# A change to a kernel

A Trainium2 kernel in raw Bass. Each change is traced through the code before it is run; then its result is given, and at the end why.

## The inputs

From the reference program:

~~~python
kernel_name = 'mk_xattn_ffn_d4_seqx_r4_557b29'
~~~

The reference program's inputs, by name, type and shape:

~~~text
x: float32 [4, 512, 256]
ctx_1024: float32 [4, 512, 256]
mask_BxSxS2_ff0: float32 [4, 512, 512]
L0_xattn_Wq: float32 [256, 256]
L0_xattn_Wk: float32 [256, 256]
L0_xattn_Wv: float32 [256, 256]
L0_xattn_Wo: float32 [256, 256]
L0_ffn_attention_mask: float32 [4, 1, 1024, 1024]
L0_ffn_position_ids: int32 [4, 1024]
L0_ffn_router_w: float32 [256, 1]
L0_ffn_router_b: float32 [1]
L0_ffn_wq: float32 [256, 256]
L0_ffn_wk: float32 [256, 256]
L0_ffn_wv: float32 [256, 256]
L0_ffn_wo: float32 [256, 256]
L0_ffn_w1: float32 [256, 1024]
L0_ffn_w2: float32 [1024, 256]
L0_ffn_ln1: float32 [256]
L0_ffn_ln2: float32 [256]
L1_ffn_clip_x: float32 [1]
L1_ffn_clip_down: float32 [1]
L1_ffn_w_gate: float32 [704, 256]
L1_ffn_w_up: float32 [704, 256]
L1_ffn_w_down: float32 [256, 704]
L2_xattn_Wq: float32 [256, 256]
L2_xattn_bq: float32 [256]
L2_xattn_Wk: float32 [256, 256]
L2_xattn_bk: float32 [256]
L2_xattn_Wv: float32 [256, 256]
L2_xattn_bv: float32 [256]
L2_xattn_Wo: float32 [256, 256]
L2_xattn_bo: float32 [256]
L2_ffn_w_router: float32 [8, 256]
L2_ffn_w1_stack: float32 [8, 256, 256]
L2_ffn_w2_stack: float32 [8, 256, 256]
L2_ffn_ws1: float32 [512, 256]
L2_ffn_ws2: float32 [256, 512]
L3_xattn_ln_g: float32 [256]
L3_xattn_ln_b: float32 [256]
L3_xattn_cln_g: float32 [256]
L3_xattn_cln_b: float32 [256]
L3_xattn_Wq: float32 [256, 1024]
L3_xattn_Wkv: float32 [256, 128]
L3_xattn_Wout: float32 [1024, 256]
L3_xattn_W1: float32 [256, 2048]
L3_xattn_W2: float32 [1024, 256]
L3_ffn_gate_w: float32 [8, 256]
L3_ffn_w1: float32 [8, 256, 704]
L3_ffn_w2: float32 [8, 704, 256]
L3_ffn_w3: float32 [8, 256, 704]
~~~

## The kernel

This version passes the check below. Parts that the changes do not touch are left out, as marked.

~~~python
from contextlib import ExitStack
import concourse.bass as bass
from concourse import mybir
ALU = mybir.AluOpType
ACT = mybir.ActivationFunctionType
AX = mybir.AxisListType.X
F32 = mybir.dt.float32
F16 = mybir.dt.float16
BF16 = mybir.dt.bfloat16
I32 = mybir.dt.int32
P = 128
B = 4
S = 512
D = 256
TT = S // P
DC = D // P
NEG = -3.0e38
ROUND = 12582912.0
class Stage:
    def __init__(self, core, name):
        self.core, self.nc, self.name, self.ctx = core, core.nc, name, ExitStack()
        self.sems = []
# ... lines 23 to 29 left out
    def sb(self, name, shape, dt=F32):
        return self.ctx.enter_context(self.nc.sbuf_tensor(f"{self.name}_{name}", shape, dt))
    def sem(self, name):
        self.sems.append(self.nc.alloc_semaphore(f"{self.name}_{name}"))
        return self.sems[-1]
    def block(self):
        return self.ctx.enter_context(self.nc.Block())
class Chain:
    def __init__(self, eng, sem, base=0):
        self.eng, self.sem, self.base, self.n = eng, sem, base, 0
    def __call__(self, ins):
        self.n += 1
        ins.then_inc(self.sem, 1)
        self.eng.wait_ge(self.sem, self.base + self.n)
class Steps:
    def __init__(self, sem, names):
        assert len(set(names)) == len(names)
        self.sem, self.names, self.next = sem, names, 0
# ... lines 48 to 55 left out
    def __init__(self, st, tag="", eps=1e-5):
        self.st, self.nc, self.core, self.eps = st, st.nc, st.core, eps
        self.bn = st.sb(f"bn{tag}", [P, TT, 6])
        self.mv = st.sb(f"mv{tag}", [P, TT, 2])
        self.var = st.sb(f"var{tag}", [P, TT])
        self.rstd = st.sb(f"rstd{tag}", [P, TT])
        self.stats = st.sem(f"norm{tag}_stats")
        self.rstd_ready = st.sem(f"norm{tag}_rstd")
    def vector(self, dve, it, src, dst, done):
        for part in self.parts(dve, it, src, dst, done):
            part()
    def parts(self, dve, it, src, dst, done):
        link = Chain(dve, self.stats, it * self.LINKS)
# ... lines 69 to 74 left out
        dve.nop(nofuse=True)
# ... lines 76 to 92 left out
    def __init__(self, nc, ctx, dram):
        self.nc, self.dram = nc, dram
        self.x = ctx.enter_context(nc.sbuf_tensor("x_sb", [P, B * TT, D], F32))
        self.ident = ctx.enter_context(nc.sbuf_tensor("ident", [P, P], F32))
        self.neg_half = ctx.enter_context(nc.sbuf_tensor("neg_half", [P, 8], F32))
        self.ps = ctx.enter_context(nc.psum_tensor("ps", [P, 8, S], F32))
# ... lines 99 to 116 left out
        last = nc.tensor.transpose(core.ps[:, bank, j * P:(j + 1) * P], src[:, j, c * P:(c + 1) * P], core.ident[:])
    last.then_inc(inc, 1)
def sigmoid_attention_stage(core):
    nc, dram = core.nc, core.dram
    HG = 4
    UNITS = HG * TT * 2
    SLOTS = 3
    LATE = 2
    RING = DC + 3 * HG + HG + TT
    HALF = 16
    with Stage(core, "l0x") as st:
# ... lines 128 to 251 left out
        def _(dve):
# ... lines 253 to 256 left out
            with dve.Fori(0, B) as b:
                ring, full, his = [0], [0], [0]
                def take():
                    ring[0] += 1
                    full[0] += 1
                    dve.wait_ge(ring_full, b * (RING - HG) + full[0])
                    return ring_bank(ring[0] - 1)
# ... lines 264 to 280 left out
                def rows(g):
# ... lines 282 to 300 left out
def mixture_of_depths_stage(core):
    nc, dram = core.nc, core.dram
    K = S // 8
    HALF = 64
    T2 = 2
    H, HD = 16, 16
    HG, STRIP = 4, 32
    F = 1024
    FT = F // P
    NA = D + 2
    with Stage(core, "l0f") as st:
# ... lines 312 to 332 left out
        hT = st.sb("hT", [P, DC, T2 * P])
        ln1, ln2 = st.sb("ln1", [P, DC]), st.sb("ln2", [P, DC])
        wq, wk, wv, wo = (st.sb(n, [P, DC, D]) for n in ("wq", "wk", "wv", "wo"))
        w1 = st.sb("w1", [P, DC, F])
        w2 = st.sb("w2", [P, FT, D])
# ... lines 338 to 353 left out
        order = st.sem("vector_order")
# ... lines 355 to 564 left out
            ve_s.done(V.tensor_scalar(work[:], work[:], -1.0, None, ALU.add), "slots")
# ... lines 566 to 681 left out
    nc, dram = core.nc, core.dram
# ... lines 683 to 768 left out
                ve_s.done(V.tensor_copy(xnT[:], ps[:, 6:8, :]), "xT")
# ... lines 770 to 787 left out
def quantised_ffn_stage(core):
    nc, dram = core.nc, core.dram
    F = 704
    FT = -(-F // P)
    rows = [min(P, F - f * P) for f in range(FT)]
    QMAX = 127.0
    SLOTS = 3
    with Stage(core, "l1f") as st:
        norm = Norm(st)
        xn = st.sb("xn", [P, B * TT, D])
        hT = st.sb("hT", [P, FT, B * S])
        hq = st.sb("hq", [P, FT, S], BF16)
        silu = st.sb("silu", [P, SLOTS, S])
# ... lines 801 to 806 left out
        wraw = {n: st.sb(f"{n}_raw", [P, FT, D]) for n in ("gate", "up")}
        wraw["down"] = st.sb("down_raw", [P, DC, F])
        wmax = {n: st.sb(f"{n}_max", [P, DC if n == "down" else FT]) for n in wraw}
        winv = {n: st.sb(f"{n}_inv", [P, DC if n == "down" else FT]) for n in wraw}
        wlev = {n: st.sb(f"{n}_levels", list(wraw[n].shape), BF16) for n in wraw}
        wT = {n: st.sb(f"{n}T", [P, DC, F] if n != "down" else [P, FT, D], BF16) for n in wraw}
# ... lines 813 to 818 left out
        own, whole, scale, inv = (st.sb(n, [P, 2]) for n in ("own", "whole", "scale", "inv"))
        part = st.sb("part", [P, TT, D])
        small_in, weights_in = st.sem("small_in"), st.sem("weights_in")
        xn_ready, max_ready, order = st.sem("xn_ready"), st.sem("max_ready"), st.sem("vector_order")
# ... lines 823 to 827 left out
        xq_ready, xT_full, xT_ready = st.sem("xq_ready"), st.sem("xT_full"), st.sem("xT_ready")
        both_full, silu_ready, hidden_ready = st.sem("gate_up_full"), st.sem("silu_ready"), st.sem("hidden_ready")
        hq_ready, down_full, rows_out = st.sem("hq_ready"), st.sem("down_full"), st.sem("rows_out")
# ... lines 831 to 854 left out
        def _(act):
            act.wait_ge(small_in, 32)
            nc.scalar.activation(ratio[:], clip[:], ACT.Sigmoid).then_inc(act_ratio, 1)
            with act.Fori(0, B) as b:
                for f, m in enumerate(rows):
                    act.wait_ge(both_full, b * FT + f + 1)
                    act.wait_ge(hidden_ready, b * FT + max(f + 1, SLOTS))
                    nc.scalar.activation(silu[0:m, f % SLOTS, :], core.ps[0:m, 2 * (f % SLOTS), :], ACT.Silu,
                                         scale=gate_scale[0:m, f:f + 1]).then_inc(silu_ready, 1)
# ... lines 864 to 904 left out
                        last = nc.tensor.matmul(ps[:, 6 + j % 2, 0:D], hq[0:m, f, j * P:(j + 1) * P], wT["down"][0:m, f, :],
                                                start=(f == 0), stop=(f == FT - 1))
                    last.then_inc(down_full, 1)
        @block.vector
        def _(dve):
# ... lines 910 to 933 left out
            for n in ("gate", "up", "down"):
                tiles = [(c, P) for c in range(DC)] if n == "down" else list(enumerate(rows))
                for f, m in tiles:
# ... lines 937 to 940 left out
                    if n != "down":
                        dst = gate_scale if n == "gate" else up_scale
# ... lines 943 to 948 left out
            for c in range(DC):
                pe_w.wait(dve, f"down{c}")
                turned = ps[:, c, :].bitcast(BF16)
                V.tensor_copy(wT["down"][:, 0:FT - 1, c * P:(c + 1) * P], turned[:, 0:(FT - 1) * P].rearrange("p (f n) -> p f n", n=P))
                ve_w.done(V.tensor_copy(wT["down"][0:rows[-1], FT - 1, c * P:(c + 1) * P], turned[0:rows[-1], (FT - 1) * P:FT * P]),
                          f"down{c}")
            for c in range(DC):
                last = V.tensor_scalar(diag[:, c * P:(c + 1) * P], core.ident[:], wmax["down"][:, c:c + 1], None, ALU.mult)
# ... lines 957 to 987 left out
def autocorrelation_stage(core):
    nc, dram = core.nc, core.dram
    BEST = 12
    with Stage(core, "l2x") as st:
# ... lines 992 to 1008 left out
        part = st.sb("part", [P, TT, D])
        rows = dram["delay_rows"]
        weights_in, bias_in, ctx_in, ctx_used = (st.sem(n) for n in ("weights_in", "bias_in", "ctx_in", "ctx_used"))
        xn_ready, order, rows_out, circulant_in = (st.sem(n) for n in ("xn_ready", "order", "rows_out", "circulant_in"))
# ... lines 1013 to 1123 left out
                ve_a.done(V.tensor_copy(xnT[:], ps[:, 4:6, :]), "xT")
# ... lines 1125 to 1163 left out
class Router:
    def __init__(self, st, name, keep_turned):
        self.st, self.nc, self.core, self.w_name, self.keep_turned = st, st.nc, st.core, name, keep_turned
        self.norm = Norm(st)
        self.xn = st.sb("xn", [P, TT, D])
        self.xnT = st.sb("xnT", [P, DC, S])
        if keep_turned:
            self.xT = st.sb("xT", [P, B, DC, S])
        self.kept_rows = st.sb("kept_rows", [P, B * TT, D])
        self.w = st.sb("w_router", [P, DC, 8])
        self.logits = st.sb("logits", [P, B * TT, 8])
        self.probs = st.sb("probs", [P, B * TT, 16])
        self.marked = st.sb("marked", [P, B * TT, 16])
        self.best = st.sb("best", [P, B * TT, 8])
        self.chosen = st.sb("chosen", [P, B * TT, 8])
        self.top, self.total, self.inv = (st.sb(n, [P, B * TT]) for n in ("top", "total", "inv"))
        self.w_in, self.xn_ready, self.order = st.sem("router_in"), st.sem("xn_ready"), st.sem("router_order")
        self.pe = Steps(st.sem("pe_router_steps"), ["xT", "logits"])
        self.ve = Steps(st.sem("vector_router_steps"), ["xT", "logits"])
        self.kept = st.sem("kept")
        self.centred, self.exp_done = st.sem("centred"), st.sem("exp_done")
# ... lines 1185 to 1189 left out
    def tensor(self, pe):
        nc, ps = self.nc, self.core.ps
        pe.wait_ge(self.w_in, 16)
        with pe.Fori(0, B) as b:
# ... lines 1194 to 1198 left out
            self.ve.wait(pe, "xT", b)
# ... lines 1200 to 1205 left out
    def scalar(self, act):
        nc = self.nc
        with act.Fori(0, B) as b:
            act.wait_ge(self.xn_ready, b + 1)
            rows = nc.scalar.activation(self.kept_rows[:, bass.ds(b * TT, TT), :], self.xn[:], ACT.Copy)
            if self.keep_turned:
                self.ve.wait(act, "xT", b)
                rows = nc.scalar.activation(self.xT[:, b, :, :], self.xnT[:], ACT.Copy)
            rows.then_inc(self.kept, 1)
        act.wait_ge(self.centred, 1)
        nc.scalar.activation(self.logits[:], self.logits[:], ACT.Exp).then_inc(self.exp_done, 1)
    def vector(self, dve):
        V, ps = self.nc.vector, self.core.ps
        def norm(b):
            self.norm.vector(dve, b, lambda j: self.core.x[:, b * TT + j, :], lambda j: self.xn[:, j, :], self.xn_ready)
        def batch(b, last):
            self.pe.wait(dve, "xT", b)
            dve.wait_ge(self.xn_ready, b + 1)
            self.ve.done(V.tensor_copy(self.xnT[:], ps[:, 0:2, :]), "xT")
            dve.wait_ge(self.kept, b + 1)
            if not last:
                norm(b + 1)
            self.pe.wait(dve, "logits", b)
            self.ve.done(V.tensor_copy(self.logits[:, bass.ds(b * TT, TT), :],
                                       ps[:, 2, 0:TT * 8].rearrange("p (j e) -> p j e", e=8)), "logits")
# ... lines 1231 to 1235 left out
        link = Chain(dve, self.order)
        shape = [P, B * TT, 8]
# ... lines 1238 to 1255 left out
class Slots:
    E = 8
    T = B * TT
    N = 2 * P
    K = (2 * T * P + E * (N - 1)) // N
    W = D + 2
    LOOPED = (K - 2) // 2
    def __init__(self, st, router, scaled):
        T, E, K, W, N = self.T, self.E, self.K, self.W, self.N
        U32 = mybir.dt.uint32
        self.nc, self.core, self.router, self.scaled, self.dram = st.nc, st.core, router, scaled, st.core.dram
        self.earlier, self.ones = st.sb("earlier", [P, P]), st.sb("ones", [P, P])
        self.numbers = st.sb("numbers", [P, T, 2])
        self.starts = st.sb("starts", [P, E])
        self.block_no = st.sb("block_no", [P, K])
        self.spare_no = st.sb("spare_no", [P, 2 * K])
        self.blank = st.sb("blank", [P, 2 * K, W])
        self.y_in = self.blank[:, 0:2 * T, 0:D].rearrange("p (c t) d -> p c t d", c=2)
        self.slot, self.is_second = (st.sb(n, [P, T, E]) for n in ("slot", "is_second"))
        self.sums = st.sb("sums", [P, 2, T, E])
        self.filled = st.sb("filled", [P, E, E])
        self.blocks, self.ends, self.counts = st.sb("blocks", [P, E]), st.sb("ends", [P, 2, E]), st.sb("counts", [P, E])
        self.ended = st.sb("ended", [P, K, E])
        self.expert, self.expert_no = st.sb("expert", [P, K]), st.sb("expert_no", [P, K], I32)
        self.slots, self.slot_no = st.sb("slots", [P, T, 2]), st.sb("slot_no", [P, T, 2], U32)
        self.slot_sum = st.sb("slot_sum", [P, T])
# ... lines 1282 to 1288 stand in the diff
        self.const_in, self.cleared, self.blank_ready = st.sem("const_in"), st.sem("cleared"), st.sem("blank_ready")
        self.placed, self.ranks_full, self.experts_known = st.sem("placed"), st.sem("ranks_full"), st.sem("experts_known")
        self.rows_ready, self.scattered = st.sem("rows_ready"), st.sem("scattered")
        self.xs_in = [st.sem(f"xs_in{i}") for i in range(2)]
        self.turned, self.xT_ready = st.sem("turned"), st.sem("xT_ready")
        self.y_ready, self.row_no_ready = st.sem("y_ready"), st.sem("row_no_ready")
        self.y_out = [st.sem(f"y_out{i}") for i in range(2)]
        self.y_back = [st.sem(f"y_back{b}") for b in range(B)]
        self.added = st.sem("added")
    def sync_constants(self, sp):
        dram = self.dram
        for dst, name in ((self.earlier, "earlier"), (self.numbers, "choice_numbers"), (self.spare_no, "spare_numbers")):
            sp.dma_start(dst[:], dram[name]).then_inc(self.const_in, 16)
        sp.dma_start(self.starts[:], dram["block_starts"].to_broadcast([P, self.E])).then_inc(self.const_in, 16)
        sp.dma_start(self.block_no[:], dram["block_numbers"].to_broadcast([P, self.K])).then_inc(self.const_in, 16)
# ... lines 1304 to 1311 left out
    def sync_blocks(self, sp, first, second):
        K = self.K
        def second_of(r, i):
            second(self.sync_expert(sp, r * 2 + i), r, i)
        def step(r, i, left=3):
            first(self.sync_expert(sp, r * 2 + i), r, i)
            if left > 1:
                sp.wait_ge(self.xT_ready, r * 2 + i)
# ... lines 1320 to 1328 left out
        sp.wait_ge(self.xT_ready, 1)
# ... lines 1330 to 1336 left out
    def sync_collect(self, sp):
        for i in range(2):
            sp.wait_ge(self.y_out[i], 32 * ((self.K + 1 - i) // 2))
        for b in range(B):
            for c in range(2):
                at = (c * B + b) * S
                sp.dma_start(self.y_in[:, c, b * TT:(b + 1) * TT, :],
                             self.dram["y_rows"][at:at + S, :].rearrange("(j p) d -> p j d", p=P)).then_inc(self.y_back[b], 16)
# ... lines 1345 to 1359 left out
    def pool_return(self, pool, r, i):
        k = r * 2 + i
        pool.wait_ge(self.y_ready, k + 1 + 2)
# ... lines 1363 to 1365 left out
        pool.nop(nofuse=True)
# ... lines 1367 to 1377 left out
        nc, ps, TE = self.nc, self.core.ps, self.T * self.E
# ... lines 1379 to 1385 left out
    def tensor_turn(self, pe, r, i):
# ... lines 1387 to 1391 left out
        last.then_inc(self.turned, 1)
    def tensor_blocks(self, pe, up, down):
        K, turn = self.K, self.tensor_turn
        turn(pe, 0, 0)
        up(0, 0)
        turn(pe, 0, 1)
        with pe.Fori(0, self.LOOPED) as r:
            for i in range(2):
                up(r + i, 1 - i)
                turn(pe, r + 1, i)
                down(r, i)
        for k in range(2 * self.LOOPED, K):
            if k + 1 < K:
                up((k + 1) // 2, (k + 1) % 2)
# ... lines 1406 to 1424 stand in the diff
        sums, ends, counts, blocks, slot, slots, is_second = (
            self.sums, self.ends, self.counts, self.blocks, self.slot, self.slots, self.is_second)
        chosen = self.router.chosen[:]
        per_choice = [P, T, E]
        link(V.tensor_copy(sums[:, 0], chosen))
        n, at = 1, 0
        while n < T:
            V.tensor_copy(sums[:, 1 - at, 0:n, :], sums[:, at, 0:n, :])
            link(V.tensor_tensor(sums[:, 1 - at, n:T, :], sums[:, at, n:T, :], sums[:, at, 0:T - n, :], ALU.add))
            n, at = 2 * n, 1 - at
        assert at == 0
        V.tensor_tensor(sums[:, 1], sums[:, 0], chosen, ALU.subtract).then_inc(self.placed, 1)
# ... lines 1437 to 1443 left out
        n, at = 1, 0
        while n < E:
            V.tensor_copy(ends[:, 1 - at, 0:n], ends[:, at, 0:n])
            link(V.tensor_tensor(ends[:, 1 - at, n:E], ends[:, at, n:E], ends[:, at, 0:E - n], ALU.add))
            n, at = 2 * n, 1 - at
# ... lines 1449 to 1453 left out
        V.tensor_scalar(self.expert_no[:], self.expert[:], float(E - 1), None, ALU.min).then_inc(self.experts_known, 1)
# ... lines 1455 to 1459 left out
        link(V.tensor_tensor(slots[:, :, 0], self.slot_sum[:], slots[:, :, 1], ALU.subtract))
# ... lines 1461 to 1464 left out
        link(V.tensor_tensor(slot[:], score, is_second[:], ALU.subtract))
        V.tensor_copy(self.out_rows[:, :, :, D], self.numbers[:])
        link(V.tensor_reduce(self.weight[:, :, 0], slot[:], AX, ALU.add))
        V.tensor_copy(self.out_rows[:, :, :, D + 1], self.weight[:])
        for t in range(T):
            for c in range(2):
# ... lines 1471 to 1487 stand in the diff
        with dve.Fori(0, self.LOOPED) as r:
            for i in range(2):
                product(r + i, 1 - i)
                take(dve, r + 1, i)
        for k in range(2 * self.LOOPED, K - 1):
            product((k + 1) // 2, (k + 1) % 2)
            if k + 2 < K:
                take(dve, (k + 2) // 2, k % 2)
    def vector_collect(self, dve):
        for b in range(B):
            dve.wait_ge(self.y_back[b], 32)
            for c in range(2):
                rows = self.core.x[:, b * TT:(b + 1) * TT, :]
# ... lines 1501 to 1503 left out
def relu_experts_stage(core):
    nc, dram = core.nc, core.dram
    FT = 2
    UNITS = 2 * B
    with Stage(core, "l2f") as st:
        router = Router(st, "l2f_router", keep_turned=True)
        slots = Slots(st, router, scaled=False)
        K, N = slots.K, slots.N
        ws1, ws2 = st.sb("ws1", [P, 2, DC, FT * P]), st.sb("ws2", [P, 2, FT, D])
        w1, w2 = st.sb("w1", [P, 2, DC, FT * P]), st.sb("w2", [P, 2, FT, D])
        relu, hT = st.sb("relu_shared", [P, 2, FT, S]), st.sb("hT_shared", [P, 2, FT, S])
# ... lines 1515 to 1518 left out
        w1_in, w2_in = [st.sem(f"w1_in{i}") for i in range(2)], [st.sem(f"w2_in{i}") for i in range(2)]
        up_full, relu_ready, hidden_ready, down_full = (
            st.sem(n) for n in ("up_full", "relu_ready", "hidden_ready", "down_full"))
        block = st.block()
        @block.sync
        def _(sp):
# ... lines 1525 to 1528 left out
            def first(e, r, i):
                if not (isinstance(r, int) and r == 0):
                    sp.wait_ge(up_full, r * 2 + i - 1)
                sp.dma_start(w1[:, i, :, :], dram["l2f_w1"][e].rearrange("(c p) f -> p c f", p=P)).then_inc(w1_in[i], 16)
            def second(e, r, i):
                sp.wait_ge(down_full, r * 2 + i + 1)
                sp.dma_start(w2[:, i, :, :], dram["l2f_w2"][e].rearrange("(c p) f -> p c f", p=P)).then_inc(w2_in[i], 16)
# ... lines 1536 to 1544 left out
        def _(pe):
            ps = core.ps
            pe.sem_inc(down_full, 2)
# ... lines 1548 to 1577 left out
            def up(r, i):
                k = r * 2 + i
                pe.wait_ge(w1_in[i], (r + 1) * 16)
                pe.wait_ge(slots.xT_ready, k + 1)
# ... lines 1582 to 1587 left out
            def down(r, i):
                k = r * 2 + i
                pe.wait_ge(w2_in[i], (r + 1) * 16)
                pe.wait_ge(hidden_ready, k + 1 + 2)
                pe.wait_ge(slots.y_ready, k + 1)
# ... lines 1593 to 1596 left out
                last.then_inc(down_full, 1)
            slots.tensor_blocks(pe, up, down)
        @block.scalar
        def _(act):
            act.sem_inc(slots.y_ready, 2)
            act.sem_inc(relu_ready, 2)
# ... lines 1603 to 1610 left out
            def gate(r, i):
                k = r * 2 + i
                act.wait_ge(up_full, k + 1)
                act.wait_ge(hidden_ready, k + 1)
                nc.scalar.activation(relu_b[:, i, :, :], core.ps[:, i, :].rearrange("p (f n) -> p f n", f=FT), ACT.Relu
                                     ).then_inc(relu_ready, 1)
            def out(r, i, wait):
                act.wait_ge(down_full, r * 2 + i + 1 + 2)
                if wait:
                    act.wait_ge(slots.y_out[i], r * 32)
                for j in range(2):
                    last = nc.scalar.activation(slots.y[:, i, j, :], core.ps[:, 4 + i, j * D:(j + 1) * D], ACT.Copy,
                                                scale=slots.weight_of[:, i, j:j + 1])
                last.then_inc(slots.y_ready, 1)
            slots.scalar_blocks(act, gate, out)
        @block.vector
        def _(dve):
            ps, V = core.ps, nc.vector
            dve.sem_inc(hidden_ready, 2)
# ... lines 1630 to 1643 left out
            def add(u):
                b = u % B
                for j in range(TT):
                    rows = core.x[:, b * TT + j, :]
# ... lines 1648 to 1650 left out
                    V.tensor_tensor(rows, rows, ps[:, 4 + j, 0:D], ALU.add).then_inc(shared_done, 1)
# ... lines 1652 to 1655 left out
                add(u)
            def product(r, i):
                k = r * 2 + i
# ... lines 1659 to 1683 stand in the diff
        def _(sp):
            router.sync(sp)
            slots.sync_constants(sp)
# ... lines 1687 to 1699 stand in the diff
                sp.wait_ge(slots.added, 2 * b + 2)
                sp.dma_start(out[b].rearrange("(j p) d -> p j d", p=P), core.x[:, b * TT:(b + 1) * TT, :]).then_inc(stored, 16)
            sp.wait_ge(stored, 16 * B)
# ... lines 1703 to 1709 left out
        def _(pe):
            ps = core.ps
            pe.sem_inc(down_full, 2)
            router.tensor(pe)
# ... lines 1714 to 1737 stand in the diff
        def _(act):
# ... lines 1739 to 1772 stand in the diff
    HP = H // 2
    FT = 8
    UNITS = H * TT
    LAG_T, LAG_C, LAG_O, LAG_R = 2, 3, 5, 7
    RING = 2 * DC + 2 + HP + HP + HP + TT
    with Stage(core, "l3x") as st:
        norm1, norm2, normc = Norm(st), Norm(st, "_again"), Norm(st, "_ctx")
# ... lines 1780 to 1785 stand in the diff
        xnT, cnT = st.sb("xnT", [P, DC, S]), st.sb("cnT", [P, DC, S])
        ctx, mask = st.sb("ctx", [P, TT, D]), st.sb("mask", [P, TT, S])
        k_hi, k_lo = st.sb("k_hi", [P, S], F16), st.sb("k_lo", [P, S], F16)
        v = st.sb("v", [P, TT, HD])
        q2 = st.sb("q2", [P, H, S], F16)
        oT = st.sb("oT", [P, HP, S])
        silu = st.sb("silu", [P, 3, S])
        hT = st.sb("hT", [P, FT, S])
# ... lines 1794 to 1801 left out
        both_full, silu_ready, hidden_ready = st.sem("both_full"), st.sem("silu_ready"), st.sem("hidden_ready")
        scores_full, biased_ready, exp_done = st.sem("scores_full"), st.sem("biased_ready"), st.sem("exp_done")
        turned, out_done, inv_ready = st.sem("turned"), st.sem("out_done"), st.sem("inv_ready")
# ... lines 1805 to 1807 left out
        def _(sp):
            for dst, name in ((wq, "l3x_wq"), (wk, "l3x_wk"), (wv, "l3x_wv"), (w1, "l3x_w1"), (wout, "l3x_wout"), (w2, "l3x_w2")):
                sp.dma_start(dst[:], dram[name].rearrange("(c p) n -> p c n", p=P)).then_inc(weights_in, 16)
            sp.dma_start(gains[:], dram["l3x_gains"]).then_inc(small_in, 16)
            with sp.Fori(0, B) as b:
                sp.wait_ge(ctx_used, b + 1)
                sp.dma_start(ctx[:], dram["ctx"][b].rearrange("(j p) d -> p j d", p=P)).then_inc(ctx_in, 16)
                sp.wait_ge(batch_done, b + 1)
# ... lines 1816 to 1825 stand in the diff
            pe.sem_inc(batch_done, 1)
            pe.sem_inc(ctx_used, 1)
            pe.sem_inc(turned, 4)
            pe.sem_inc(out_done, 4)
            pe.wait_ge(weights_in, 16 * 6)
            with pe.Fori(0, B) as b:
                ring = [0]
                def claim():
                    n = ring[0]
                    ring[0] += 1
                    pe.wait_ge(ring_free, b * RING + n + 1)
                    return 6 + n % 2
                def emptied():
                    pe.wait_ge(ring_free, b * RING + ring[0] + 2)
# ... lines 1840 to 1844 left out
                pe.sem_inc(ctx_used, 1)
# ... lines 1846 to 1861 left out
                for f in range(FT):
                    pe.wait_ge(hidden_ready, b * FT + max(f + 1, 3))
# ... lines 1864 to 1867 left out
                    last.then_inc(both_full, 1)
                emptied()
                pe.wait_ge(hidden_ready, (b + 1) * FT + 3)
                for u in range(UNITS + LAG_O):
# ... lines 1872 to 1879 left out
                    if 0 <= t < UNITS:
# ... lines 1881 to 1885 left out
                        last.then_inc(turned, 1)
                    n = u - LAG_O
                    if n >= 0:
# ... lines 1889 to 1892 left out
                        at = ((h % 2) * TT + j) * HD
# ... lines 1894 to 1913 left out
                pe.sem_inc(batch_done, 1)
                assert ring[0] == RING
        @block.scalar
        def _(act):
            ps = core.ps
            act.sem_inc(exp_done, 4)
            act.sem_inc(copied[0], 2)
            with act.Fori(0, B) as b:
                act.wait_ge(ring_full, b * (RING - HP) + 2 * DC + 1)
                nc.scalar.activation(k_hi[:], ps[:, 6 + 2 * DC % 2, :], ACT.Copy).then_inc(hi_ready, 1)
                for g in range(HP):
                    n = 2 * DC + 2 + g
                    act.wait_ge(ring_full, b * (RING - HP) + n + 1)
                    for i in range(2):
                        last = nc.scalar.activation(q2[0:HD, 2 * g + i, :], ps[i * HD:(i + 1) * HD, 6 + n % 2, :], ACT.Copy,
                                                    scale=HD ** -0.5)
# ... lines 1930 to 1934 left out
                for u in range(UNITS + LAG_C):
# ... lines 1936 to 1942 left out
                    if t >= 0 and t % 2 == 0:
                        act.wait_ge(turned, b * UNITS + t + 1 + 4)
                        act.wait_ge(out_done, b * UNITS + t + 1)
                        nc.scalar.activation(probT[:, t % 4, :], ps[:, 2 + t % 4, :], ACT.Copy).then_inc(copied[0], 1)
        @block.vector
        def _(dve):
            ps, V = core.ps, nc.vector
            dve.sem_inc(ring_free, 2)
            dve.sem_inc(hidden_ready, 3)
            dve.sem_inc(biased_ready, 2)
            dve.sem_inc(copied[1], 2)
            dve.wait_ge(small_in, 16)
            def norms(b):
                first = norm1.parts(dve, b, lambda j: core.x[:, b * TT + j, :], lambda j: xn[:, j, :], xn_ready)
                again = norm2.parts(dve, b, lambda j: xn[:, j, :], lambda j: xn2[:, j, :], xn2_ready)
                context = normc.parts(dve, b, lambda j: ctx[:, j, :], lambda j: ctx[:, j, :], cn_ready)
                return [*first, lambda: dve.wait_ge(xn_ready, b + 1), *again,
                        lambda: dve.wait_ge(ctx_in, b * 16 + 16), *context]
            def batch(b, following):
                ring, full = [0], [0]
                def take():
                    ring[0] += 1
                    full[0] += 1
                    dve.wait_ge(ring_full, b * (RING - HP) + full[0])
                    return 6 + (ring[0] - 1) % 2
# ... lines 1968 to 1973 left out
                V.tensor_tensor(k_lo[:], ps[:, bank, :], k_hi[:], ALU.subtract).then_inc(ring_free, 1)
                V.tensor_copy(v[:], ps[:, take(), 0:TT * HD].rearrange("p (j d) -> p j d", j=TT)).then_inc(ring_free, 1)
# ... lines 1976 to 1983 left out
                for f in range(FT):
                    dve.wait_ge(silu_ready, b * FT + f + 1)
                    V.tensor_tensor(hT[:, f, :], silu[:, f % 3, :], ps[:, 2 * (f % 3), :], ALU.mult).then_inc(hidden_ready, 1)
                dve.wait_ge(mask_in, b * 16 + 16)
                def rows(g):
# ... lines 1989 to 1998 left out
                for u in range(UNITS + LAG_C):
# ... lines 2000 to 2010 left out
                    if t >= 0 and t % 2 == 1:
                        dve.wait_ge(turned, b * UNITS + t + 1 + 4)
# ... lines 2013 to 2018 left out
                for g in range(HP):
                    V.tensor_copy(oT[:, g, :], ps[:, take(), :]).then_inc(ring_free, 1)
# ... lines 2021 to 2030 left out
        core = Core(nc, ctx, dram)
# ... lines 2032 to 2039 left out
        gated_experts_stage(core, out)
def lay_out(inputs):
    import numpy as np
# ... lines 2043 to 2048 stand in the diff
        "ctxT": a["ctx_1024"].transpose(0, 2, 1),
        "ctxT_back": a["ctx_1024"].transpose(0, 2, 1).reshape(B, D, TT, P)[:, :, :, ::-1].reshape(B, D, S),
        "lo_rows": np.where(np.arange(P) % 32 < 16, 0.0, -1.0).astype(np.float32)[:, None],
# ... lines 2052 to 2056 left out
    arrays |= {
        "pos": a["L0_ffn_position_ids"][:, 0:S].reshape(B, TT, P).transpose(2, 0, 1).reshape(P, B * TT),
        "attention_mask": a["L0_ffn_attention_mask"][:, 0, 0:S, 0:S],
        "slot_base": np.array([[0], [64], [0], [64]], np.float32),
# ... lines 2061 to 2078 left out
    share = np.full(S, 2.0 / (S * D))
    share[0] = share[S // 2] = 1.0 / (S * D)
    inverse = (basis * share)[(-t) % S].T
    arrays |= {
        **{f"l2x_{n}": a[f"L2_xattn_{n}"] for n in ("Wq", "Wk", "Wv", "Wo")},
        **{f"l2x_{n}": a[f"L2_xattn_{n}"][None] for n in ("bq", "bk", "bv", "bo")},
        "dft_basis": basis.astype(np.float32),
        "dft_inverse": inverse.astype(np.float32),
        "l2f_router": a["L2_ffn_w_router"].T,
        "l2f_w1": a["L2_ffn_w1_stack"].transpose(0, 2, 1),
        "l2f_w2": a["L2_ffn_w2_stack"].transpose(0, 2, 1),
# ... lines 2090 to 2096 stand in the diff
    arrays |= {
        "earlier": np.triu(np.ones((P, P), np.float32), 1),
        "choice_numbers": np.stack([token, B * S + token], 2).astype(np.float32),
        "spare_numbers": (2 * B * S + np.arange(2 * blocks * P)).reshape(2 * blocks, P).T.astype(np.float32),
        "block_starts": np.arange(0, 8 * 256, 256, dtype=np.float32)[None],
        "block_numbers": np.arange(blocks, dtype=np.float32)[None],
    }
    kv = a["L3_xattn_Wkv"]
    arrays |= {
# ... lines 2106 to 2112 left out
        "l3x_gains": np.stack([a[f"L3_xattn_{n}"].reshape(DC, P) for n in ("ln_g", "ln_b", "cln_g", "cln_b")]
                              ).transpose(2, 0, 1),
    }
    return {k: np.ascontiguousarray(v) for k, v in arrays.items()}
def kernel(**inputs):
    import concourse.bacc as bacc
    from concourse.bass_utils import run_bass_kernel_spmd
    nc = bacc.Bacc("TRN2", target_bir_lowering=False, num_devices=1)
    arrays = lay_out(inputs)
    dram = {k: nc.dram_tensor(f"in_{k}", v.shape, mybir.dt.from_np(v.dtype), kind="ExternalInput").ap()
# ... lines 2123 to 2128 stand in the diff
    build(nc, dram, out)
    result = run_bass_kernel_spmd(nc, [{f"in_{k}": v for k, v in arrays.items()}], core_ids=[0])
    return result.results[0]["out_x"]
~~~

## The check

Each version is built for the chip and then run in the instruction-level simulator with its race detector on. The run must end, and the outputs must be finite and agree with the reference within bounds. A version can fail by a data race, a semaphore race, a deadlock, NaN or inf, wrong values, a read of memory that it has not written, or a refusal by the build. The simulator fills memory that was never written with NaN and refuses most reads of bytes that still belong to an earlier tile. The race detector takes semaphore waits and drains, with what follows from them, as order. Queue order serves between TensorE's matmuls and transposes, except in the row-tile case below; on another engine it does not order a compute instruction's write after an earlier compute instruction's read, whatever the distance. It also counts as data races, when nothing orders them, two engines on one PSUM bank and 32-partition quadrant, reads included; two matmuls from different row tiles of one tiling mode into one bank and quadrant; and two Pool instructions in which different Q7 cores both read or both write the same 16 partitions, the cores being counted from each operand's start partition. A wait on an engine's compute instruction covers its earlier compute instructions. Most reads of SBUF or PSUM bytes last written under another tensor's name are refused, padding included.

## Change 1, to the kernel above

~~~diff
--- before.py
+++ after.py
@@ -1282,7 +1282,8 @@
         self.weight = st.sb("weight", [P, T, 2])
         self.out_rows = st.sb("out_rows", [P, T, 2, W])
         self.xs = st.sb("xs", [P, 2, 2, W])
-        self.xT = st.sb("xT_block", [P, 2, DC, N])
+        if not scaled:
+            self.xT = st.sb("xT_block", [P, 2, DC, N])
         self.y = st.sb("y", [P, 2, 2, D])
         self.numbers_of, self.weight_of = st.sb("numbers_of", [P, K, 2]), st.sb("weight_of", [P, 2, 2])
         self.row_no = st.sb("row_no", [P, 2, 2], U32)
@@ -1406,19 +1407,25 @@
             if k + 2 < K:
                 turn(pe, (k + 2) // 2, k % 2)
             down(k // 2, k % 2)
-    def scalar_blocks(self, act, gate, out):
+    def scalar_blocks(self, act, gate, out, take=lambda r, i: None):
         K = self.K
+        take(0, 0)
         gate(0, 0)
+        take(0, 1)
         for i in range(2):
             gate(i, 1 - i)
+            take(1, i)
             out(0, i, wait=False)
-        with act.Fori(1, (K - 1) // 2) as r:
+        with act.Fori(1, self.LOOPED) as r:
             for i in range(2):
                 gate(r + i, 1 - i)
+                take(r + 1, i)
                 out(r, i, wait=True)
-        for k in range((K - 1) // 2 * 2, K):
+        for k in range(2 * self.LOOPED, K):
             if k + 1 < K:
                 gate((k + 1) // 2, (k + 1) % 2)
+            if k + 2 < K:
+                take((k + 2) // 2, k % 2)
             out(k // 2, k % 2, wait=True)
     def vector_places(self, dve, link, score):
         V, ps, T, E, K, N = self.nc.vector, self.core.ps, self.T, self.E, self.K, self.N
@@ -1471,17 +1478,16 @@
                 weight = self.weight[:, t, c:c + 1] if self.scaled else 1.0
                 last = V.tensor_scalar(self.out_rows[:, t, c, 0:D], self.router.kept_rows[:, t, :], weight, None, ALU.mult)
             last.then_inc(self.rows_ready, 1)
-    def vector_take(self, dve, r, i):
+    def vector_take(self, dve, r, i, tokens):
         V, k, xs = self.nc.vector, r * 2 + i, self.xs
         dve.wait_ge(self.turned, k + 1)
         V.tensor_copy(self.numbers_of[:, bass.ds(k, 1), :], xs[:, i, :, D:D + 1].rearrange("p j o -> p o j"))
         if not self.scaled:
             dve.wait_ge(self.y_ready, k + 1)
             V.tensor_copy(self.weight_of[:, i, :], xs[:, i, :, D + 1])
-        V.tensor_copy(self.xT[:, i, :, :], self.core.ps[:, 6 + i, :].rearrange("p (c n) -> p c n", c=DC)
-                      ).then_inc(self.xT_ready, 1)
-    def vector_blocks(self, dve, product):
-        K, take = self.K, self.vector_take
+        tokens(r, i).then_inc(self.xT_ready, 1)
+    def vector_blocks(self, dve, product, tokens):
+        K, take = self.K, lambda dve, r, i: self.vector_take(dve, r, i, tokens)
         take(dve, 0, 0)
         product(0, 0)
         take(dve, 0, 1)
@@ -1659,25 +1665,31 @@
                 dve.wait_ge(relu_ready, k + 1 + 2)
                 dve.wait_ge(down_full, k + 1)
                 V.tensor_tensor(hT_b[:, i, :, :], relu_b[:, i, :, :], relu_b[:, i, :, :], ALU.mult).then_inc(hidden_ready, 1)
-            slots.vector_blocks(dve, product)
+            def tokens(r, i):
+                return V.tensor_copy(slots.xT[:, i, :, :], ps[:, 6 + i, :].rearrange("p (c n) -> p c n", c=DC))
+            slots.vector_blocks(dve, product, tokens)
             slots.vector_collect(dve)
 def gated_experts_stage(core, out):
     nc, dram = core.nc, core.dram
     F = 704
     FT = -(-F // P)
-    rows = [min(P, F - f * P) for f in range(FT)]
+    LAST = F - (FT - 1) * P
+    COLS = DC * 2 * F
     RING = 3
     with Stage(core, "l3f") as st:
         router = Router(st, "l3f_router", keep_turned=False)
         slots = Slots(st, router, scaled=True)
         K, N = slots.K, slots.N
-        w1, w3 = (st.sb(n, [P, 2, DC, F]) for n in ("w1", "w3"))
-        w2 = st.sb("w2", [P, 2, FT, D])
+        w13 = st.sb("w13", [P, 2, 2, COLS], F16)
+        w2 = st.sb("w2", [P, 2, 2, FT * D], F16)
+        x_hi, x_lo = (st.sb(n, [P, 2, DC, N], F16) for n in ("x_hi", "x_lo"))
         silu = st.sb("silu", [P, RING, N])
-        hT = st.sb("hT", [P, 2, FT, N])
+        h = st.sb("h", [P, RING, N])
+        h_hi, h_lo = (st.sb(n, [P, 2, FT, N], F16) for n in ("h_hi", "h_lo"))
+        x_hi_ready = st.sem("x_hi_ready")
         w13_in, w2_in = [st.sem(f"w13_in{i}") for i in range(2)], [st.sem(f"w2_in{i}") for i in range(2)]
-        both_full, silu_ready, hidden_ready, down_full = (
-            st.sem(n) for n in ("both_full", "silu_ready", "hidden_ready", "down_full"))
+        both_full, silu_ready, hidden_ready, h_hi_ready, h_lo_ready, down_full = (
+            st.sem(n) for n in ("both_full", "silu_ready", "hidden_ready", "h_hi_ready", "h_lo_ready", "down_full"))
         stored = st.sem("stored")
         block = st.block()
         @block.sync
@@ -1687,13 +1699,10 @@
             def gates(e, r, i):
                 if not (isinstance(r, int) and r == 0):
                     sp.wait_ge(both_full, (r * 2 + i - 1) * FT)
-                for dst, name in ((w1, "l3f_w1"), (w3, "l3f_w3")):
-                    sp.dma_start(dst[:, i, :, :], dram[name][e].rearrange("(c p) f -> p c f", p=P)).then_inc(w13_in[i], 16)
+                sp.dma_start(w13[:, i, :, :], dram["l3f_parts"][e, :, :, 0:COLS]).then_inc(w13_in[i], 16)
             def downs(e, r, i):
                 sp.wait_ge(down_full, r * 2 + i + 1)
-                sp.dma_start(w2[:, i, 0:FT - 1, :], dram["l3f_w2"][e, 0:(FT - 1) * P, :].rearrange("(f p) d -> p f d", p=P)
-                             ).then_inc(w2_in[i], 16)
-                sp.dma_start(w2[0:rows[-1], i, FT - 1, :], dram["l3f_w2"][e, (FT - 1) * P:F, :]).then_inc(w2_in[i], 16)
+                sp.dma_start(w2[:, i, :, :], dram["l3f_parts"][e, :, :, COLS:COLS + FT * D]).then_inc(w2_in[i], 16)
             slots.sync_blocks(sp, gates, downs)
             slots.sync_collect(sp)
             for b in range(B):
@@ -1714,24 +1723,29 @@
             slots.tensor_ranks(pe)
             def up(r, i):
                 k = r * 2 + i
-                pe.wait_ge(w13_in[i], (r + 1) * 32)
+                pe.wait_ge(w13_in[i], (r + 1) * 16)
                 pe.wait_ge(slots.xT_ready, k + 1)
-                for f, m in enumerate(rows):
+                for f in range(FT):
                     pe.wait_ge(hidden_ready, k * FT + f + 1)
-                    for g, w in enumerate((w1, w3)):
-                        for c in range(DC):
-                            last = nc.tensor.matmul(ps[0:m, f % RING, g * N:(g + 1) * N], w[:, i, c, f * P:f * P + m],
-                                                    slots.xT[:, i, c, :], start=(c == 0), stop=(c == DC - 1))
+                    for g in range(2 if f < FT - 1 else 1):
+                        at = (2 * f + g) * P
+                        passes = [(c, part, x) for c in range(DC) for part, x in ((0, x_hi), (0, x_lo), (1, x_hi))]
+                        for n, (c, part, x) in enumerate(passes):
+                            last = nc.tensor.matmul(ps[:, f % RING, g * N:(g + 1) * N],
+                                                    w13[:, i, part, c * 2 * F + at:c * 2 * F + at + P], x[:, i, c, :],
+                                                    start=(n == 0), stop=(n == len(passes) - 1))
                     last.then_inc(both_full, 1)
             def down(r, i):
                 k = r * 2 + i
-                pe.wait_ge(w2_in[i], (r + 1) * 32)
-                pe.wait_ge(hidden_ready, (k + 1) * FT + RING)
+                pe.wait_ge(w2_in[i], (r + 1) * 16)
+                pe.wait_ge(h_lo_ready, (k + 1) * FT + RING)
                 pe.wait_ge(slots.y_ready, k + 1)
                 for j in range(2):
-                    for f, m in enumerate(rows):
+                    passes = [(f, part, hT, P) for f in range(FT - 1) for part, hT in ((0, h_hi), (0, h_lo), (1, h_hi))]
+                    passes += [(FT - 1, 0, h_hi, P), (FT - 1, 1, h_hi, LAST)]
+                    for n, (f, part, hT, m) in enumerate(passes):
                         last = nc.tensor.matmul(ps[:, 4 + i, j * D:(j + 1) * D], hT[0:m, i, f, j * P:(j + 1) * P],
-                                                w2[0:m, i, f, :], start=(f == 0), stop=(f == FT - 1))
+                                                w2[0:m, i, part, f * D:(f + 1) * D], start=(n == 0), stop=(n == len(passes) - 1))
                 last.then_inc(down_full, 1)
             slots.tensor_blocks(pe, up, down)
         @block.scalar
@@ -1739,34 +1753,104 @@
             ps = core.ps
             act.sem_inc(slots.y_ready, 2)
             router.scalar(act)
+            def high_tokens(r, i):
+                act.wait_ge(slots.turned, r * 2 + i + 1)
+                nc.scalar.activation(x_hi[:, i, :, :], ps[:, 6 + i, :].rearrange("p (c n) -> p c n", c=DC), ACT.Copy
+                                     ).then_inc(x_hi_ready, 1)
+            def high(k, i, f):
+                m = P if f < FT - 1 else LAST
+                act.wait_ge(hidden_ready, k * FT + f + 1 + RING)
+                nc.scalar.activation(h_hi[0:m, i, f, :], h[0:m, f % RING, :], ACT.Copy).then_inc(h_hi_ready, 1)
             def gate(r, i):
                 k = r * 2 + i
-                for f, m in enumerate(rows):
+                act.wait_ge(down_full, k + 1)
+                for f in range(FT):
+                    m = P if f < FT - 1 else LAST
                     act.wait_ge(both_full, k * FT + f + 1)
                     act.wait_ge(hidden_ready, k * FT + f + 1)
                     nc.scalar.activation(silu[0:m, f % RING, :], ps[0:m, f % RING, 0:N], ACT.Silu).then_inc(silu_ready, 1)
+                    if f:
+                        high(k, i, f - 1)
+                high(k, i, FT - 1)
             def out(r, i, wait):
                 act.wait_ge(down_full, r * 2 + i + 1 + 2)
                 if wait:
                     act.wait_ge(slots.y_out[i], r * 32)
                 nc.scalar.activation(slots.y[:, i, :, :], ps[:, 4 + i, :], ACT.Copy).then_inc(slots.y_ready, 1)
-            slots.scalar_blocks(act, gate, out)
+            slots.scalar_blocks(act, gate, out, high_tokens)
         @block.vector
         def _(dve):
             ps, V = core.ps, nc.vector
             dve.sem_inc(hidden_ready, RING)
+            dve.sem_inc(h_lo_ready, RING)
             link = router.vector(dve)
             link(V.tensor_tensor(router.logits[:], router.chosen[:], router.probs[:, :, 0:8], ALU.mult))
             slots.vector_places(dve, link, router.logits[:])
+            def low(k, i, f):
+                dve.wait_ge(h_hi_ready, k * FT + f + 1)
+                if f < FT - 1:
+                    V.tensor_tensor(h_lo[:, i, f, :], h[:, f % RING, :], h_hi[:, i, f, :], ALU.subtract).then_inc(h_lo_ready, 1)
+                else:
+                    V.tensor_tensor(h_hi[LAST:P, i, f, :], h[0:LAST, f % RING, :], h_hi[0:LAST, i, f, :], ALU.subtract
+                                    ).then_inc(h_lo_ready, 1)
             def product(r, i):
                 k = r * 2 + i
                 dve.wait_ge(down_full, k + 1)
-                for f, m in enumerate(rows):
+                for f in range(FT):
                     dve.wait_ge(silu_ready, k * FT + f + 1)
-                    V.tensor_tensor(hT[0:m, i, f, :], silu[0:m, f % RING, :], ps[0:m, f % RING, N:2 * N], ALU.mult
-                                    ).then_inc(hidden_ready, 1)
-            slots.vector_blocks(dve, product)
+                    dve.wait_ge(h_lo_ready, k * FT + f + 1)
+                    if f < FT - 1:
+                        V.tensor_tensor(h[:, f % RING, :], silu[:, f % RING, :], ps[:, f % RING, N:2 * N], ALU.mult
+                                        ).then_inc(hidden_ready, 1)
+                    else:
+                        V.tensor_tensor(h[0:LAST, f % RING, :], silu[0:LAST, f % RING, :], ps[LAST:P, f % RING, 0:N], ALU.mult
+                                        ).then_inc(hidden_ready, 1)
+                    if f:
+                        low(k, i, f - 1)
+                low(k, i, FT - 1)
+            def low_tokens(r, i):
+                dve.wait_ge(x_hi_ready, r * 2 + i + 1)
+                return V.tensor_tensor(x_lo[:, i, :, :], ps[:, 6 + i, :].rearrange("p (c n) -> p c n", c=DC),
+                                       x_hi[:, i, :, :], ALU.subtract)
+            slots.vector_blocks(dve, product, low_tokens)
             slots.vector_collect(dve)
+class WeightSplit:
+    E, COLS = 8, 4352
+    CUTS = 4
+    M = COLS // CUTS
+    PER = E * CUTS // B
+    def __init__(self, st):
+        self.nc, self.dram = st.nc, st.core.dram
+        self.raw, self.parts = st.sb("raw", [P, 2, self.M]), st.sb("raw_parts", [P, 2, 2, self.M], F16)
+        self.raw_in = [st.sem(f"raw_in{i}") for i in range(2)]
+        self.parts_out = [st.sem(f"parts_out{i}") for i in range(2)]
+        self.order = st.sem("split_order")
+    def load(self, pool, b, c):
+        pool.dma_start(self.raw[:, c % 2, :], self.dram["l3f_weights"][b * (self.E // B) + c // self.CUTS, :,
+                                                                       (c % self.CUTS) * self.M:(c % self.CUTS + 1) * self.M]
+                       ).then_inc(self.raw_in[c % 2], 16)
+    def batch(self, pool, b, first=False, last=False):
+        G = self.nc.gpsimd
+        link = Chain(pool, self.order, b * self.PER * 2)
+        for c in range(self.PER):
+            i = c % 2
+            if c + 1 < self.PER:
+                self.load(pool, b, c + 1)
+            elif not last:
+                self.load(pool, b + 1, 0)
+            raw, hi, lo = self.raw[:, i, :], self.parts[:, i, 0, :], self.parts[:, i, 1, :]
+            pool.wait_ge(self.raw_in[i], (b * self.PER + c - i) * 8 + 16)
+            if not (first and c < 2):
+                pool.wait_ge(self.parts_out[i], (b * self.PER + c - i) * 8)
+            pool.nop(nofuse=True)
+            link(G.tensor_copy(hi, raw))
+            link(G.tensor_tensor(lo, raw, hi, ALU.subtract))
+            pool.dma_start(self.dram["l3f_parts"][b * (self.E // B) + c // self.CUTS, :, :,
+                                                  (c % self.CUTS) * self.M:(c % self.CUTS + 1) * self.M],
+                           self.parts[:, i, :, :]).then_inc(self.parts_out[i], 16)
+    def finish(self, pool):
+        for i in range(2):
+            pool.wait_ge(self.parts_out[i], self.E * self.CUTS * 8)
 def parallel_attention_stage(core):
     nc, dram = core.nc, core.dram
     H, HD = 16, 64
@@ -1780,6 +1864,7 @@
         wq, w1 = st.sb("wq", [P, DC, H * HD]), st.sb("w1", [P, DC, 2 * FT * P])
         wk, wv = st.sb("wk", [P, DC, P]), st.sb("wv", [P, DC, HD])
         wout, w2 = st.sb("wout", [P, HP, D]), st.sb("w2", [P, FT, D])
+        split = WeightSplit(st)
         gains = st.sb("gains", [P, 4, DC])
         xn = st.sb("xn", [P, TT, D])
         xn2 = st.sb("xn2", [P, TT, D])
@@ -1816,10 +1901,19 @@
                 sp.dma_start(mask[:], dram["mask"][b].rearrange("(j p) s -> p j s", p=P)).then_inc(mask_in, 16)
         @block.gpsimd
         def _(pool):
-            with pool.Fori(0, B) as b:
+            def norms(b):
                 norm1.pool(pool, b)
                 norm2.pool(pool, b)
                 normc.pool(pool, b)
+            norms(0)
+            split.load(pool, 0, 0)
+            norms(1)
+            split.batch(pool, 0, first=True)
+            with pool.Fori(1, B - 1) as b:
+                norms(b + 1)
+                split.batch(pool, b)
+            split.batch(pool, B - 1, last=True)
+            split.finish(pool)
         @block.tensor
         def _(pe):
             ps = core.ps
@@ -2043,6 +2137,13 @@
     a = {k: np.asarray(v) for k, v in inputs.items()}
     def strips(w):
         return np.repeat(w.reshape(D, 16, 1, 16), 2, 2).reshape(D, 512)
+    def expert_columns(gate, up, down):
+        E, F = gate.shape[0], gate.shape[2]
+        cuts = [*range(0, F, P), F]
+        up_proj = np.concatenate([w[:, :, s:e] for s, e in zip(cuts, cuts[1:]) for w in (gate, up)], 2)
+        down = np.concatenate([down, down[:, cuts[-2]:]], 1)
+        return np.concatenate([up_proj.reshape(E, DC, P, 2 * F).transpose(0, 2, 1, 3).reshape(E, P, -1),
+                               down.reshape(E, -1, P, D).transpose(0, 2, 1, 3).reshape(E, P, -1)], 2)
     arrays = {
         "x": a["x"],
         "ctx": a["ctx_1024"],
@@ -2090,7 +2191,7 @@
         "l2f_ws1": a["L2_ffn_ws1"].reshape(2, D, D).transpose(0, 2, 1),
         "l2f_ws2": a["L2_ffn_ws2"].T.reshape(2, D, D),
         "l3f_router": a["L3_ffn_gate_w"].T,
-        **{f"l3f_{n}": a[f"L3_ffn_{n}"] for n in ("w1", "w2", "w3")},
+        "l3f_weights": expert_columns(a["L3_ffn_w1"], a["L3_ffn_w3"], a["L3_ffn_w2"]),
     }
     token = np.arange(B * S).reshape(B * TT, P).T
     blocks = (2 * B * S + 8 * 255) // 256
@@ -2123,6 +2224,7 @@
             for k, v in arrays.items()}
     out = nc.dram_tensor("out_x", (B, S, D), F32, kind="ExternalOutput").ap()
     dram["delay_rows"] = nc.dram_tensor("delay_rows", (B, 2 * S), F32).ap()
+    dram["l3f_parts"] = nc.dram_tensor("l3f_parts", (8, P, 2, arrays["l3f_weights"].shape[2]), F16).ap()
     slots = arrays["spare_numbers"].size
     dram["xs_rows"] = nc.dram_tensor("xs_rows", (slots, D + 2), F32).ap()
     dram["y_rows"] = nc.dram_tensor("y_rows", (2 * B * S + slots, D), F32).ap()
~~~

### Trace

**Step 1. Hunks in diff order.**
- `Slots`: `xT_block` is allocated only when not `scaled`.
- `scalar_blocks`: a `take` hook; the loop is `Fori(1, self.LOOPED)` and the tail starts at `2 * self.LOOPED`.
- `vector_take`/`vector_blocks`: `tokens(r, i)` supplies the instruction that increments `xT_ready`.
- l2f: `tokens` holds the old copy.
- l3f: new `w13`, `w2`, `x_hi`, `x_lo`, `h`, `h_hi`, `h_lo`; semaphores `x_hi_ready`, `h_hi_ready`, `h_lo_ready`; one DMA per weight slot from `l3f_parts`; fp16 passes in banks 0-2 and 4-5.
- `WeightSplit`: Pool cuts `l3f_weights` into fp16 halves during l3x.
- `lay_out`/`kernel`: `expert_columns` and the DRAM tensor `l3f_parts`.

**Step 2. Loop split.** K = (4096 + 2040)//256 = 23, LOOPED = 10. The prologue gives gate 0, 1, 2, take 0 to 3, out 0, 1. Trip r=1: gate 3, take 4, out 2, gate 4, take 5, out 3. Trip r=9 ends with gate 20, take 21, out 19. Tail: k=20 gate 21, take 22, out 20; k=21 gate 22, out 21; k=22 out. Every block appears once. In l2f the hook does nothing and the sequence is unchanged.

**Step 3. Host layout.** The cuts are 0, 128, ..., 640, 704. Columns interleave gate and up, so `at = (2 * f + g) * P` is right for f<5. At f=5, `at` is 1280 and 128 columns hold 64 gate then 64 up, ending at 1408 = 2F. COLS = 2816; down is 704 + 64 = 768 rows, 6·256 = 1536 columns; the total 4352 equals `WeightSplit.COLS`. M = 1088, PER = 8. The repeated down rows match `h_hi[LAST:P]`, which holds the low part, so `(FT-1, 0, h_hi, P)` sums hi·w_hi + lo·w_hi and `(FT-1, 1, h_hi, LAST)` adds hi·w_lo. The arithmetic agrees, lacking only lo·lo.

**Step 4. WeightSplit counts.** Chunk n = 8b + c, slot i: the load wait is (n−i)·8 + 16. For n=0 that is 16, n=9 gives 80 (five loads of slot 1), n=31 gives 256. The parts wait (n−i)·8 covers all earlier stores of that slot; n=0, 1 skip it. Could the load of n+1 overwrite a raw slot still being read? It was read by n−1, and both of those instructions went through `link`, which waits on completion. `tensor_tensor` reads `hi` after that same wait, as does the store DMA. Chain base is b·16 for 16 links per batch. Each slot semaphore has one DMA in flight, as the Trainium skill's DMA page asks. `finish` wants 256 = 16 stores × 16 per slot, which closes the write side. The stage hand-over is in left-out lines and is not judged.

**Step 5. Pool order.** Norms run 0, 1, (2, 3 in `Fori(1, 3)`), batches 0, (1, 2), 3; batch 2 loads chunk (3, 0). No split wait depends on another engine, so the delayed norms cost time only.

**Step 6. Tokens.** Does the ACT read of bank 6+i meet another access? ACT waits `turned` ≥ k+1; DVE waits `x_hi_ready` ≥ k+1 before reading that bank. PE turns k+2 only after `up(k)`, whose `xT_ready` wait covers the DVE read and, through it, the ACT read. Is x_hi slot i still read by `up(k)` when rewritten? ACT needs `turned` ≥ k+3, from a PE instruction after those matmuls, and matmuls complete in program order. x_lo inherits this through `x_hi_ready`.

**Step 7. Rings of 3.** Global index n = 6k+f; 6 is a multiple of 3, so slots line up across blocks. PE waits `hidden_ready` ≥ n+1 with 3 preloaded, so product n−3 is done before bank n%3 is rewritten. `silu` has the same guard. Product n waits `h_lo_ready` ≥ n+1, hence low n−3 is complete; that low waited for high n−3, so both readers of h are gone. The DVE read of h in `low` follows product n through `hidden_ready`, ACT and `h_hi_ready`, not through mere queue order. The explicit self-wait settles the write after read.

**Step 8. Double slots of h_hi and h_lo.** For block k, ACT waits `down_full` ≥ k+1 and DVE the same; with two preloaded, down k−2 is complete. The last `low` writes partitions 64-127 of h_hi after high(5) wrote 0-63. `down` waits `h_lo_ready` ≥ 6k+9, all six lows, which imply the highs.

**Step 9. A cycle?** Block 0: ACT silu 0, silu 1, high 0, silu 2, high 1, ...; DVE product 0, product 1, low 0, product 2, low 1. High 0 needs product 0; low 0 needs high 0; product 3 needs low 0, already earlier on DVE; PE f=3 needs product 0. High 5 needs product 5, which precedes low 4; low 4 needs high 4, before silu-free high 5. Across blocks: gate 2 needs down 0, while PE runs up 1, turn 2, down 0, up 2; ACT's take 2 needs only turn 2, and down 0 needs product 0 and preloaded `y_ready`. In the tail, down 22 needs `y_ready` ≥ 23, reached after out 20. The waits always point backwards.

**Step 10. Operands.** At f=5 the product reads SBUF partition 0 and PSUM partition 64. The Trainium skill's VectorE page restricts start quadrants only between two SBUF inputs; `low` has both at 0. Pool touches SBUF only. Two up groups in one bank finish one after the other, so a later start clears no open sum. All h_hi rows are written: 64 by ACT, 64 by DVE. An fp16 subtract output already exists in `k_lo`.

**Step 11. Weight DMAs.** w13 slot reuse waits `both_full` ≥ (k−1)·6, which is all of up k−2; w2 waits `down_full` ≥ k+1. One DMA per trip gives (r+1)·16.

**Step 12. Space.** l3f: persistent 16,928, router about 28,600, slots about 94,200, new buffers 57,344: near 197,000 of about 212,800 bytes. l3x gains 17,408 to about 164,400 on visible lines; the left-out buffers have about 48,000, so no shortage shows.

**Step 13. Weighing.** The riskiest new access is the ring slot of h, written by DVE and read by ACT and DVE; `dve.wait_ge(h_lo_ready, k * FT + f + 1)` closes it. The fp16 split leaves small rounding. What remains uncertain is hidden l3x space and builder rules. The forecast is a pass.

Verdict before the run: it passes the check (chance of passing: 84 in 100).

### Result

The version passed the check.

## Why change 1 passed

A near version produced NaN or inf:

~~~text
NonfiniteError: l3f_h_hi has 164 nonfinite elements, 0.50048828125%
~~~

From that version to this one:

~~~diff
--- before.py
+++ after.py
@@ -1769,6 +1769,5 @@
                     act.wait_ge(both_full, k * FT + f + 1)
                     act.wait_ge(hidden_ready, k * FT + f + 1)
-                    nc.scalar.activation(silu[0:m, f % RING, :], ps[0:m, f % RING, 0:N], ACT.Silu, scale=2.0 ** -8
-                                         ).then_inc(silu_ready, 1)
+                    nc.scalar.activation(silu[0:m, f % RING, :], ps[0:m, f % RING, 0:N], ACT.Silu).then_inc(silu_ready, 1)
                     if f:
                         high(k, i, f - 1)
@@ -1778,6 +1777,5 @@
                 if wait:
                     act.wait_ge(slots.y_out[i], r * 32)
-                nc.scalar.activation(slots.y[:, i, :, :], ps[:, 4 + i, :], ACT.Copy, scale=2.0 ** -16
-                                     ).then_inc(slots.y_ready, 1)
+                nc.scalar.activation(slots.y[:, i, :, :], ps[:, 4 + i, :], ACT.Copy).then_inc(slots.y_ready, 1)
             slots.scalar_blocks(act, gate, out, high_tokens)
         @block.vector
@@ -1834,5 +1832,5 @@
     def batch(self, pool, b, first=False, last=False):
         G = self.nc.gpsimd
-        link = Chain(pool, self.order, b * self.PER * 3)
+        link = Chain(pool, self.order, b * self.PER * 2)
         for c in range(self.PER):
             i = c % 2
@@ -1843,7 +1841,7 @@
             raw, hi, lo = self.raw[:, i, :], self.parts[:, i, 0, :], self.parts[:, i, 1, :]
             pool.wait_ge(self.raw_in[i], (b * self.PER + c - i) * 8 + 16)
-            link(G.tensor_scalar(raw, raw, 256.0, None, ALU.mult))
             if not (first and c < 2):
                 pool.wait_ge(self.parts_out[i], (b * self.PER + c - i) * 8)
+            pool.nop(nofuse=True)
             link(G.tensor_copy(hi, raw))
             link(G.tensor_tensor(lo, raw, hi, ALU.subtract))
~~~

The place most likely to break is the float16 copy in `high`: `nc.scalar.activation(h_hi[0:m, i, f, :], h[0:m, f % RING, :], ACT.Copy)`. The rule is float16's own range, about 65504. It comes from the number format, not from a skill page.

In the near version, `G.tensor_scalar(raw, raw, 256.0, None, ALU.mult)` scaled every expert weight. `scale=2.0 ** -8` in the Silu undid that for the gate. The up projection in `ps[:, f % RING, N:2 * N]` kept its factor, so `h` was 256 times too large until `out` applied `scale=2.0 ** -16`. That was algebraically consistent, but any element whose unscaled |h| exceeds roughly 256 became infinite in `h_hi` first.

The message names `l3f_h_hi`. Its 164 elements at 0.50048828125% make a set of 32768, which is 128 × 256, one full `[P, N]` slice, so likely one of the copies with f < 5.

The passing version keeps the raw scale through `link(G.tensor_copy(hi, raw))`, and the same copy stays finite. Most of the other differing lines follow from removing the multiply: the Chain base falls from three links per chunk to two, and the two scales go. The diff also adds `pool.nop(nofuse=True)` after the two waits; it computes no value, and nothing printed ties it to the message. The ordering is closed separately by `dve.wait_ge(h_lo_ready, k * FT + f + 1)` and `act.wait_ge(down_full, k + 1)`. A run with larger activations is not shown.

On a chip. No chip run of this version is shown, and a pass in the simulator leaves that open.

The trace in hindsight. The forecast was right. Steps 4 and 6 to 9 decided it by closing the new rings, double slots and cross-engine waits, and step 3 by matching the packed layout. The trace never asked whether the values written to `h_hi`, `x_hi` or the weight halves fit float16. Step 13's "The fp16 split leaves small rounding" took the range for granted, and that is where the near version failed. The result settles the doubts about hidden l3x space and builder rules. Steps 4 and 12 leaned on left-out lines for the stage hand-over and about 48,000 bytes of room.

To carry over. When fp32 operands are split into float16 halves, follow any scale factor through each intermediate and check the largest value at every float16 write, not only that the factors cancel at the output.
